# A change to a kernel

A Trainium2 kernel in raw Bass. Each change is traced through the code before it is run; then its result is given, and at the end why.

## The inputs

The reference program's inputs, by name, type and shape:

~~~text
x: float32 [3125, 256]
src: int32 [50000]
dst: int32 [50000]
L0_gnn_W_in: float32 [256, 256]
L0_gnn_b_in: float32 [256]
L0_gnn_W_out: float32 [256, 256]
L0_gnn_b_out: float32 [256]
L1_gnn_W0: float32 [256, 256]
L1_gnn_att_src0: float32 [1, 8, 32]
L1_gnn_att_dst0: float32 [1, 8, 32]
L1_gnn_b0: float32 [256]
L1_gnn_W1: float32 [64, 256]
L1_gnn_att_src1: float32 [1, 1, 64]
L1_gnn_att_dst1: float32 [1, 1, 64]
L1_gnn_b1: float32 [64]
L2_gnn_W: float32 [256, 256]
L2_gnn_att_src: float32 [4, 64]
L2_gnn_att_dst: float32 [4, 64]
L2_gnn_bias: float32 [256]
L3_gnn_weight: float32 [256, 256]
L3_gnn_attn_l: float32 [4, 64]
L3_gnn_attn_r: float32 [4, 64]
~~~

## The kernel

This version passes the check below. Parts that the changes do not touch are left out, as marked.

~~~python
import concourse.bass as bass
from concourse import mybir
from contextlib import ExitStack
F32 = mybir.dt.float32
I32 = mybir.dt.int32
ALU = mybir.AluOpType
ACT = mybir.ActivationFunctionType
AX = mybir.AxisListType
DVE_ENGINE = mybir.EngineType.DVE
PE_ENGINE = mybir.EngineType.PE
N, D, E = 3125, 256, 50000
P = 128
NT = -(-N // P)
NPAD = NT * P
NLAST = N - (NT - 1) * P
ET = -(-E // P)
# ... lines 17 to 22 stand in the diff
TG = -(-ET // P)
PADF = 4096.0
RUN = -(-E // P)
RUNPAD = -(-RUN // 8) * 8
MRING = 7
MTURNS = RUNPAD // (MRING * HALF)
assert MTURNS * MRING * HALF == RUNPAD
RLAST = E - (P - 1) * RUN
MAXH = 8
SW = D + 2 * MAXH
KSTEPS = 6
BIG = 3.0e38
EPS_LN = 1e-5
CH = 5
def gnn_kernel(nc, x_in, src_in, dst_in, win, b_in, wout, b_out, w0, as0, ad0, b0,
               w2, as2, ad2, b2, w3, al3, ar3, out):
    ctx = ExitStack()
    with ctx:
        def sb(name, shape, dt=F32):
            return ctx.enter_context(nc.sbuf_tensor(name, shape, dt))
        def pb(name, shape, dt=F32):
            return ctx.enter_context(nc.psum_tensor(name, shape, dt))
        phase_sems = []
        def sem(name):
            s = nc.alloc_semaphore(name=name)
            phase_sems.append(s)
            return s
        def end_phase():
            nc.clear_and_free_semaphores(phase_sems)
            nc.all_engine_barrier()
            phase_sems.clear()
        def dram(name, shape, dt=F32):
            return nc.dram_tensor(name, shape, dt, kind="Internal").ap()
        t_term = dram("t_term", (NPAD, D))
        t_h1 = dram("t_h1", (NPAD, D + 8))
        t_h2 = dram("t_h2", (NPAD, D + 4))
        t_h3 = dram("t_h3", (NPAD, D + 4))
        t_as1 = dram("t_as1", (NPAD, 8))
        t_as2 = dram("t_as2", (NPAD, 4))
        t_al3 = dram("t_al3", (NPAD, 4))
        t_mx1 = dram("t_mx1", (P * RUN, 8))
        t_mx2 = dram("t_mx2", (P * RUN, 4))
        def rows(t):
            return t.rearrange("(b p) d -> p b d", p=P)
        x = sb("x", [P, NT, D])
        feat = sb("feat", [P, NT * SW])
        acc = sb("acc", [P, NT * SW])
        total = sb("total", [P, NT, D])
        tmp = sb("tmp", [P, NT * D])
        feat3 = feat[:, :].rearrange("p (b w) -> p b w", w=SW)
        acc3 = acc[:, :].rearrange("p (b w) -> p b w", w=SW)
        tmp3 = tmp[:, :].rearrange("p (b d) -> p b d", d=D)
        weights = sb("weights", [P, 5, 2, D])
        wraw = sb("wraw", [P, 3, 2, D])
# ... lines 77 to 83 stand in the diff
        node_ad3 = node_ad[:, :].rearrange("p (b w) -> p b w", w=2 * MAXH)
        wself = sb("wself", [P, NT, MAXH])
        mx = sb("mx", [P, NT, MAXH])
        idx_ring = sb("idx_ring", [P, MRING * HALF], I32)
        small_ring = sb("small_ring", [P, MRING, HALF * MAXH])
        step_src = sb("step_src", [P, TABLE], I32)
        step_dst = sb("step_dst", [P, TABLE])
        step_tile = sb("step_tile", [1, TABLE], I32)
        run_src = sb("run_src", [P, RUNPAD], I32)
        run_cut = sb("run_cut", [P, RUN])
        head_src = sb("head_src", [P, NT], I32)
        head_dst = sb("head_dst", [P, NT], I32)
        last_edge = sb("last_edge", [P, NT], I32)
        no_edge = sb("no_edge", [P, NT])
        deg = sb("deg", [P, NT])
        invdeg = sb("invdeg", [P, NT])
        stat = sb("stat", [P, 4, NT])
        kinv = sb("kinv", [P, KSTEPS])
        ident = sb("ident", [P, P])
        ones = sb("ones", [P, P])
        lower = sb("lower", [P, P])
        iota_n = sb("iota_n", [P, P])
        carry = sb("carry", [P, 4, P])
        psum_a = pb("psum_a", [P, 4, 512])
        psum_t = pb("psum_t", [P, 2, 512])
        psum_e = pb("psum_e", [P, 2, 512])
        acc_i = acc[:, :].bitcast(I32)
        tmp_i = tmp[:, :].bitcast(I32)
        raw_i = acc_i[:, 0:2 * TG * P].rearrange("p (k g e) -> p k g e", k=2, g=TG)
        raw_f = acc[:, 1024:1024 + 2 * TG * P].rearrange("p (k g e) -> p k g e", k=2, g=TG)
        SPAD = NT - 1 + TG * P + P
        src_t = acc[:, 2048:2048 + SPAD]
        dst_t = acc[:, 2048 + SPAD:2048 + 2 * SPAD]
        thr = acc[:, 4096:4096 + NT - 1]
        cmp = acc[:, 4200:4200 + (NT - 1) * TG].rearrange("p (b g) -> p b g", g=TG)
        cnt = acc[:, 4400:4400 + NT - 1]
        first_step = acc[:, 4450:4450 + NT - 1]
        bnum = acc[:, 4500:4500 + NT]
# ... lines 122 to 144 left out
        with nc.Block() as block:
            @block.sync
            def _(sp):
                sp.wait_ge(pads_set, 5)
                for k, a in enumerate((src_in, dst_in)):
                    full = (TG - 1) * P
                    sp.dma_start(raw_i[:, k, 0:TG - 1, :],
                                 a[0:full * P].rearrange("(g p e) -> p g e", p=P, e=P)).then_inc(rows_loaded, 16)
                    r = E // P - full
                    sp.dma_start(raw_i[0:r, k, TG - 1, :],
                                 a[full * P:(full + r) * P].rearrange("(p e) -> p e", e=P)).then_inc(rows_loaded, 16)
                    sp.dma_start(raw_i[r:r + 1, k, TG - 1, 0:E % P],
                                 a[E - E % P:E].rearrange("(p e) -> p e", p=1)).then_inc(rows_loaded, 16)
                whole = (P - 1) * RUN
                for dest, a, shift in ((run_src, src_in, 0), (cur_i, dst_in, 0)):
                    sp.dma_start(dest[0:P - 1, 0:RUN],
                                 a[0:whole].rearrange("(p e) -> p e", e=RUN)).then_inc(runs_loaded, 16)
                    sp.dma_start(dest[P - 1:P, 0:RLAST],
                                 a[whole:E].rearrange("(p e) -> p e", p=1)).then_inc(runs_loaded, 16)
                sp.dma_start(prev_i[0:1, 1:RUN], dst_in[0:RUN - 1].rearrange("(p e) -> p e", p=1)).then_inc(runs_loaded, 16)
                sp.dma_start(prev_i[1:P - 1, :], dst_in[RUN - 1:whole - 1].rearrange("(p e) -> p e", e=RUN)).then_inc(runs_loaded, 16)
                sp.dma_start(prev_i[P - 1:P, 0:RLAST], dst_in[whole - 1:E - 1].rearrange("(p e) -> p e", p=1)).then_inc(runs_loaded, 16)
            @block.scalar
            def _(act):
# ... lines 169 to 176 left out
                for k, a in enumerate((b_in, b_out, b0, b2)):
                    act.dma_start(bias[:, k, :], a.rearrange("(a n) -> a n", a=1).to_broadcast([P, D])).then_inc(v_loaded, 16)
                for k, a in enumerate((as0, ad0, as2, ad2, al3, ar3)):
                    act.dma_start(att[:, k, :], a.rearrange("(a n) -> a n", a=1).to_broadcast([P, D])).then_inc(v_loaded, 16)
                act.wait_ge(x_loaded, 32)
                act.wait_ge(v_loaded, 192)
                for w in range(3):
                    act.wait_ge(w_turned, w + 1)
                    nc.scalar.copy(weights[:, w, :, :], psum_a[:, w, :].rearrange("p (k n) -> p k n", k=2)).then_inc(w_copied, 1)
            @block.gpsimd
            def _(pool):
# ... lines 188 to 192 left out
                nc.gpsimd.memset(ident[:, :], 0.0).then_inc(pool_step, 1)
                nc.gpsimd.memset(lower[:, :], 1.0).then_inc(pool_step, 1)
                nc.gpsimd.memset(ones[:, :], 1.0).then_inc(pool_step, 1)
                nc.gpsimd.memset(acc[:, 2048:2048 + 2 * SPAD], 0.0).then_inc(pool_step, 1)
# ... lines 197 to 202 left out
                for s in range(RING * HALF):
                    nc.gpsimd.memset(msg[:, s, D:D + 1], 1.0).then_inc(consts_set, 1)
            @block.tensor
            def _(pe):
                pe.wait_ge(consts_set, 2 + RING * HALF)
                pe.wait_ge(w_loaded, 48)
                for w in range(3):
                    for k in range(2):
                        for j in range(2):
                            last = nc.tensor.transpose(psum_a[:, w, k * D + j * P:k * D + (j + 1) * P],
                                                       wraw[:, w, j, k * P:(k + 1) * P], ident[:, :])
                    last.then_inc(w_turned, 1)
                pe.wait_ge(rows_float, 1)
                for k in range(2):
                    for g in range(TG):
                        last = nc.tensor.transpose(psum_t[:, k, g * P:(g + 1) * P], raw_f[:, k, g, :], ident[:, :])
                    last.then_inc(rows_turned, 1)
                pe.wait_ge(counted, 1)
                nc.tensor.matmul(psum_e[:, 0, 0:NT - 1], ones[:, :], cnt, start=True, stop=True).then_inc(cnt_summed, 1)
            @block.vector
            def _(dve):
                done = [0]
                def link(ins):
                    done[0] += 1
                    ins.then_inc(setup_chain, 1)
# ... lines 228 to 235 left out
                link(V.tensor_scalar(thr, siota[:, 1:NT], float(P), None, ALU.mult))
# ... lines 237 to 239 left out
                nc.vector.tensor_scalar(hit[:, 0:1], bnum[:, 0:1], 1.0, None, ALU.mult).then_inc(rows_float, 1)
                link(V.tensor_tensor(cmp, raw_f[:, 1, :, P - 1].unsqueeze(1).to_broadcast([P, NT - 1, TG]),
                                     thr.unsqueeze(2).to_broadcast([P, NT - 1, TG]), ALU.is_lt))
                V.tensor_reduce(cnt, cmp, AX.X, ALU.add).then_inc(counted, 1)
                dve.wait_ge(cnt_summed, 1)
                link(V.tensor_tensor(first_step, psum_e[:, 0, 0:NT - 1], bnum[:, 1:NT], ALU.add))
                link(V.memset(bstep, 0.0))
                for b in range(NT - 1):
                    link(V.scalar_tensor_tensor(out=bstep, in0=siota, scalar=first_step[:, b:b + 1], in1=bstep,
                                                op0=ALU.is_ge, op1=ALU.add))
                link(V.tensor_copy(step_tile[0:1, :], bstep[0:1, :]))
                dve.wait_ge(rows_turned, 2)
                V.tensor_copy(src_t[:, NT - 1:NT - 1 + TG * P], psum_t[:, 0, :])
                V.memset(dst_t[:, NT - 1 + TG * P:SPAD], PADF)
                link(V.tensor_copy(dst_t[:, NT - 1:NT - 1 + TG * P], psum_t[:, 1, :]))
                V.tensor_copy(head_src[:, :], psum_t[:, 0, 0:NT])
                V.tensor_copy(head_dst[:, :], psum_t[:, 1, 0:NT])
                V.memset(fsrc, 0.0)
                link(V.tensor_scalar(step_dst[:, :], bstep, -float(P), None, ALU.mult))
                for b in range(NT):
                    lo = NT - 1 - b
                    for table, sink in ((src_t, fsrc), (dst_t, step_dst[:, :])):
                        link(V.scalar_tensor_tensor(out=hit, in0=bstep, scalar=float(b), in1=table[:, lo:lo + TABLE],
                                                    op0=ALU.is_equal, op1=ALU.mult))
                        link(V.tensor_tensor(sink, sink, hit, ALU.add))
# ... lines 265 to 267 left out
                link(V.tensor_scalar(run_cut[:, :], run_cut[:, :], -BIG, None, ALU.mult))
                V.memset(acc[:, 0:16], 0.0).then_inc(tables_ready, 1)
                dve.wait_ge(tables_ready, 1)
        def project(name, source, w):
# ... lines 272 to 276 left out
            gate = sem(name + "_gate")
            stage = acc[:, 0:CH * D]
            xt = acc[:, CH * D:2 * CH * D]
            turn = psum_t[:, :, :].rearrange("p a b -> p (a b)")
            prod = psum_a[:, :, :].rearrange("p a b -> p (a b)")[:, 0:CH * D]
            src_flat = source[:, :, :].rearrange("p b d -> p (b d)")
            turn_e = psum_e[:, 0, 0:D]
            with nc.Block() as block:
                @block.scalar
                def _(act):
                    with act.Fori(0, NT // CH) as c:
                        nc.scalar.copy(stage, src_flat[:, bass.ds(c * (CH * D), CH * D)]).then_inc(staged, 1)
                        act.wait_ge(turned, c + 1)
                        nc.scalar.copy(xt[:, 0:4 * D], turn).then_inc(copied, 1)
                        nc.scalar.copy(xt[:, 4 * D:5 * D], turn_e).then_inc(copied, 1)
                        act.wait_ge(product, c + 1)
                        act.sem_inc(gate, 1)
                        for t in range(CH):
                            nc.scalar.copy(feat[:, bass.ds(c * (CH * SW) + t * SW, D)],
                                           prod[:, t * D:(t + 1) * D]).then_inc(stored, 1)
                @block.tensor
                def _(pe):
                    with pe.Fori(0, NT // CH) as c:
                        pe.wait_ge(staged, c + 1)
                        for t in range(CH):
                            for k in range(2):
                                at = (2 * t + k) * P
                                o = turn[:, at:at + P] if t < 4 else turn_e[:, at - 8 * P:at - 7 * P]
                                last = nc.tensor.transpose(o, stage[:, at:at + P], ident[:, :])
                        last.then_inc(turned, 1)
                        pe.wait_ge(copied, c * 2 + 2)
                        for t in range(CH):
                            for k in range(2):
                                last = nc.tensor.matmul(prod[:, t * D:(t + 1) * D], xt[:, (2 * t + k) * P:(2 * t + k + 1) * P],
                                                        weights[:, w, k, :], start=(k == 0), stop=(k == 1))
                        last.then_inc(product, 1)
                        pe.wait_ge(stored, c * CH + CH)
        def edge_pass(name, table, heads, passes):
            width = D + heads if heads else D
            W = D + heads if heads else D + 1
            fetched = [sem(f"{name}_fetched{a}") for a in range(RING)]
            idx_copied = sem(name + "_e_idx_copied")
            gate = sem(name + "_e_gate")
            oh_ready = sem(name + "_e_oh_ready")
            t_done = sem(name + "_e_t_done")
            oht_ready = sem(name + "_e_oht_ready")
            ex_done = sem(name + "_e_ex_done")
            z_ready = sem(name + "_e_z_ready")
            w_ready = sem(name + "_e_w_ready")
            wm_ready = sem(name + "_e_wm_ready")
            agg_done = sem(name + "_e_agg_done")
            acc_done = sem(name + "_e_acc_done")
            chain = sem(name + "_e_chain")
# ... lines 330 to 420 stand in the diff
                    def copy_indices(g, a):
# ... lines 422 to 428 stand in the diff
                        with act.Fori(1, TURNS) as i:
                            for a in range(RING):
                                g = RING * i + a
# ... lines 432 to 530 stand in the diff
                        ECH = 4
                        V.tensor_copy(deg[:, :], acc3[:, :, D]).then_inc(chain, 1)
                        dve.wait_ge(chain, r * ECH + 1)
                        V.tensor_scalar(invdeg[:, :], deg[:, :], 1.0, None, ALU.max).then_inc(chain, 1)
                        dve.wait_ge(chain, r * ECH + 2)
                        V.reciprocal(invdeg[:, :], invdeg[:, :]).then_inc(chain, 1)
# ... lines 537 to 547 stand in the diff
        project("in", x, 0)
        end_phase()
        c0 = sem("c0")
        e0_ready = sem("e0_ready")
        e0_done = sem("e0_done")
        h0_ready = sem("h0_ready")
        h0_stored = sem("h0_stored")
        with nc.Block() as block:
            @block.vector
            def _(dve):
                V = nc.vector
                V.tensor_tensor(feat3[:, :, 0:D], feat3[:, :, 0:D],
                                bias[:, 0, :].unsqueeze(1).to_broadcast([P, NT, D]), ALU.add).then_inc(e0_ready, 1)
                dve.wait_ge(e0_done, 1)
                V.tensor_scalar(tmp[:, :], tmp[:, :], 1.0, None, ALU.add).then_inc(c0, 1)
                dve.wait_ge(c0, 1)
                V.reciprocal(tmp[:, :], tmp[:, :]).then_inc(c0, 1)
                dve.wait_ge(c0, 2)
                V.tensor_tensor(total[:, :, :], feat3[:, :, 0:D], tmp3, ALU.mult).then_inc(h0_ready, 1)
            @block.scalar
            def _(act):
                act.wait_ge(e0_ready, 1)
                nc.scalar.activation(tmp3, feat3[:, :, 0:D], ACT.Exp, scale=-1.0).then_inc(e0_done, 1)
            @block.sync
            def _(sp):
                sp.wait_ge(h0_ready, 1)
                sp.dma_start(rows(t_term), total[:, :, :]).then_inc(h0_stored, 16)
                sp.wait_ge(h0_stored, 16)
# ... lines 576 to 578 left out
        def norm_steps(link, ask_act, y):
            V = nc.vector
            link(V.tensor_reduce(stat[:, 0, :], y, AX.X, ALU.add))
            link(V.tensor_scalar(stat[:, 1, :], stat[:, 0, :], 1.0 / D, None, ALU.mult))
            ask_act(V.tensor_tensor(y, y, stat[:, 1, :].unsqueeze(2).to_broadcast([P, NT, D]), ALU.subtract))
            link(V.tensor_reduce(stat[:, 2, :], tmp3, AX.X, ALU.add))
            ask_act(V.tensor_scalar(stat[:, 3, :], stat[:, 2, :], 1.0 / D, EPS_LN, ALU.mult, ALU.add))
            link(V.reciprocal(stat[:, 0, :], stat[:, 3, :]))
            link(V.tensor_tensor(x[:, :, :], y, stat[:, 0, :].unsqueeze(2).to_broadcast([P, NT, D]), ALU.mult))
        def finish(name, kind, nh=0, bias_row=0):
            chain = sem(name + "_chain")
# ... lines 590 to 592 left out
            with nc.Block() as block:
                @block.vector
                def _(dve):
                    V = nc.vector
                    n = [0, 0]
                    def link(ins):
                        n[0] += 1
                        ins.then_inc(chain, 1)
                        dve.wait_ge(chain, n[0])
                    def ask_act(ins):
                        n[1] += 1
                        ins.then_inc(asked, 1)
                        dve.wait_ge(answered, n[1])
                    y = total[:, :, :]
                    if kind == "linear":
                        link(V.tensor_tensor(y, feat3[:, :, 0:D], bias[:, 1, :].unsqueeze(1).to_broadcast([P, NT, D]), ALU.add))
                    elif kind in ("elu", "relu"):
                        link(V.tensor_scalar(mx[:, :, 0:nh], acc3[:, :, D:D + nh], 1e-16, None, ALU.add))
                        link(V.reciprocal(mx[:, :, 0:nh], mx[:, :, 0:nh]))
                        for h in range(nh):
                            c = D // nh
                            V.tensor_tensor(y[:, :, h * c:(h + 1) * c], acc3[:, :, h * c:(h + 1) * c],
                                            mx[:, :, h:h + 1].to_broadcast([P, NT, c]), ALU.mult).then_inc(chain, 1)
                        n[0] += nh
                        dve.wait_ge(chain, n[0])
                        link(V.tensor_tensor(y, y, bias[:, bias_row, :].unsqueeze(1).to_broadcast([P, NT, D]), ALU.add))
                        if kind == "elu":
                            ask_act(V.tensor_scalar(tmp3, y, 0.0, None, ALU.min))
                            link(V.scalar_tensor_tensor(out=y, in0=y, scalar=0.0, in1=tmp3, op0=ALU.max, op1=ALU.add))
                            link(V.tensor_scalar(y, y, -1.0, None, ALU.add))
                        else:
                            link(V.tensor_scalar(y, y, 0.0, None, ALU.max))
                    else:
                        zz = mx[:, :, 0:nh]
                        c = D // nh
                        link(V.tensor_tensor(zz, zz, acc3[:, :, D:D + nh], ALU.add))
                        link(V.scalar_tensor_tensor(out=zz, in0=zz, scalar=0.01, in1=zz, op0=ALU.mult, op1=ALU.max))
                        link(V.tensor_reduce(stat[:, 0, :], zz, AX.X, ALU.max))
                        ask_act(V.tensor_tensor(zz, zz, stat[:, 0, :].unsqueeze(2).to_broadcast([P, NT, nh]), ALU.subtract))
                        link(V.tensor_reduce(stat[:, 1, :], zz, AX.X, ALU.add))
                        link(V.reciprocal(stat[:, 1, :], stat[:, 1, :]))
                        link(V.tensor_tensor(zz, zz, stat[:, 1, :].unsqueeze(2).to_broadcast([P, NT, nh]), ALU.mult))
                        for h in range(nh):
                            V.tensor_tensor(tmp3[:, :, h * c:(h + 1) * c], acc3[:, :, h * c:(h + 1) * c],
                                            mx[:, :, h:h + 1].to_broadcast([P, NT, c]), ALU.mult).then_inc(chain, 1)
                        n[0] += nh
                        dve.wait_ge(chain, n[0])
                        link(V.tensor_tensor(tmp3[:, :, 0:2 * c], tmp3[:, :, 0:2 * c], tmp3[:, :, 2 * c:4 * c], ALU.add))
                        link(V.tensor_tensor(tmp3[:, :, 0:c], tmp3[:, :, 0:c], tmp3[:, :, c:2 * c], ALU.add))
# ... lines 642 to 647 left out
                    V.memset(stat[:, 1, :], 0.0).then_inc(asked, 1)
                @block.scalar
                def _(act):
# ... lines 651 to 662 left out
                    nc.scalar.activation(stat[:, 3, :], stat[:, 3, :], ACT.Sqrt).then_inc(answered, 1)
# ... lines 664 to 668 left out
        def coefficients(name, nh, att_s, att_d, t_feat, t_score, right_in_table=False):
            chain = sem(name + "_cf_chain")
# ... lines 671 to 675 left out
            with nc.Block() as block:
                @block.vector
                def _(dve):
                    V = nc.vector
                    n = [0]
                    def link(ins):
                        n[0] += 1
                        ins.then_inc(chain, 1)
                        dve.wait_ge(chain, n[0])
# ... lines 685 to 687 left out
                    V.tensor_copy(feat3[:, :, D:D + nh], dst_score if right_in_table else src_score).then_inc(ready, 1)
                @block.sync
                def _(sp):
                    sp.wait_ge(ready, 1)
                    sp.dma_start(rows(t_feat), feat3[:, :, 0:D + nh]).then_inc(stored, 16)
                    sp.dma_start(rows(t_score), mx[:, :, 0:nh]).then_inc(stored, 16)
                    sp.wait_ge(stored, 32)
        def maxima(name, nh, t_score, t_mx):
            fetched = [sem(f"{name}_mf{a}") for a in range(MRING)]
            idx_copied = sem(name + "_m_idx")
            gate = sem(name + "_m_gate")
            gate_dve = sem(name + "_m_gate_dve")
            moved = sem(name + "_m_moved")
            chain = sem(name + "_m_chain")
# ... lines 702 to 716 left out
            with nc.Block() as block:
                @block.gpsimd
                def _(pool):
                    def group(i, a):
                        pool.wait_ge(idx_copied, i * MRING + a + 1)
                        pool.sem_inc(gate, 1)
                        for k in range(HALF):
                            s = a * HALF + k
                            pool.indirect_dma_start(
                                out=small_ring[:, a, k * nh:(k + 1) * nh], out_offset=None, in_=t_score[:, :],
                                in_offset=bass.IndirectOffsetOnAxis(ap=idx_ring[:, s:s + 1], axis=0)
                            ).then_inc(fetched[a], 16)
# ... lines 729 to 732 left out
                    for b in range(NT):
                        pool.indirect_dma_start(
                            out=mx[:, b, 0:nh], out_offset=None, in_=t_mx[:, :],
                            in_offset=bass.IndirectOffsetOnAxis(ap=last_edge[:, b:b + 1], axis=0)).then_inc(got, 16)
                @block.sync
                def _(sp):
                    sp.wait_ge(scores_ready, 1)
                    sp.dma_start(t_mx.rearrange("(p j) h -> p (j h)", p=P), scan_s).then_inc(stored, 16)
                    sp.wait_ge(stored, 16)
                @block.tensor
                def _(pe):
                    pe.wait_ge(scanned, 1)
                    nc.tensor.transpose(psum_e[0:nh, 0, 0:P], carry[:, 0, 0:nh], ident[:, :])
                    nc.tensor.transpose(psum_e[0:nh, 1, 0:P], carry[:, 1, 0:nh], ident[:, :]).then_inc(turned, 1)
                    pe.wait_ge(carried, 1)
                    nc.tensor.transpose(psum_a[:, 0, 0:nh], carry[0:nh, 2, 0:P], ident[0:nh, 0:nh]).then_inc(back, 1)
                @block.scalar
                def _(act):
                    def copy_indices(i, a):
                        nc.scalar.copy(idx_ring[:, a * HALF:(a + 1) * HALF],
                                       run_src[:, bass.ds((i * MRING + a) * HALF, HALF)]).then_inc(idx_copied, 1)
                    for a in range(MRING):
                        copy_indices(0, a)
                    with act.Fori(1, MTURNS) as i:
                        for a in range(MRING):
                            act.wait_ge(moved, (i - 1) * MRING + a + 1)
                            act.sem_inc(gate, 1)
# ... lines 760 to 763 left out
                def _(dve):
                    V = nc.vector
                    n = [0]
                    def link(ins):
                        n[0] += 1
                        ins.then_inc(chain, 1)
                        dve.wait_ge(chain, n[0])
                    with dve.Fori(0, MTURNS) as i:
                        for a in range(MRING):
                            dve.wait_ge(fetched[a], (i + 1) * 16 * HALF)
                            dve.sem_inc(gate_dve, 1)
# ... lines 775 to 777 left out
                    for h in range(nh):
                        V.tensor_tensor_scan(scan3[:, :, h], run_cut[:, :], edge3[:, 0:RUN, h], -BIG,
                                             ALU.add, ALU.max).then_inc(chain, 1)
                    n[0] += nh
                    dve.wait_ge(chain, n[0])
                    link(V.tensor_reduce(stat[:, 0, 0:1], run_cut[:, :], AX.X, ALU.min))
                    link(V.tensor_copy(carry[:, 0, 0:nh], scan3[:, RUN - 1, :]))
                    V.tensor_copy(carry[:, 1, 0:nh], stat[:, 0, 0:1].to_broadcast([P, nh])).then_inc(scanned, 1)
# ... lines 786 to 788 left out
                    V.tensor_tensor_scan(carry[0:nh, 2, 1:P], carry[0:nh, 3, 0:P - 1], psum_e[0:nh, 0, 0:P - 1], -BIG,
                                         ALU.add, ALU.max).then_inc(carried, 1)
                    dve.wait_ge(back, 1)
                    link(V.tensor_copy(stat[:, 1, 0:nh], psum_a[:, 0, 0:nh]))
                    for h in range(nh):
                        V.tensor_tensor_scan(scan3[:, :, h], run_cut[:, :], edge3[:, 0:RUN, h], stat[:, 1, h:h + 1],
                                             ALU.add, ALU.max).then_inc(chain, 1)
                    n[0] += nh
                    dve.wait_ge(chain, n[0])
                    V.memset(stat[:, 2, :], 0.0).then_inc(scores_ready, 1)
# ... lines 799 to 807 left out
                    V.tensor_tensor(wself[:, :, 0:nh], wself[:, :, 0:nh], node_ad3[:, :, 8:8 + nh], ALU.subtract).then_inc(asked, 1)
                    dve.wait_ge(answered, 1)
                    c = D // nh
                    for h in range(nh):
                        V.tensor_tensor(acc3[:, :, h * c:(h + 1) * c], feat3[:, :, h * c:(h + 1) * c],
                                        wself[:, :, h:h + 1].to_broadcast([P, NT, c]), ALU.mult).then_inc(chain, 1)
                    n[0] += nh
                    link(V.tensor_copy(acc3[:, :, D:D + nh], wself[:, :, 0:nh]))
        def last_edges():
            chain = sem("le_chain")
            summed = sem("le_summed")
            with nc.Block() as block:
                @block.tensor
                def _(pe):
                    nc.tensor.matmul(psum_a[:, 0, 0:NT], lower[:, :], deg[:, :], start=True, stop=True).then_inc(summed, 1)
                    nc.tensor.matmul(psum_a[:, 1, 0:NT], ones[:, :], deg[:, :], start=True, stop=True).then_inc(summed, 1)
                @block.vector
                def _(dve):
                    V = nc.vector
                    n = [0]
                    def link(ins):
                        n[0] += 1
                        ins.then_inc(chain, 1)
                        dve.wait_ge(chain, n[0])
# ... lines 832 to 873 left out
        with nc.Block() as block:
            @block.gpsimd
            def _(pool):
                for b in range(NT):
                    pool.indirect_dma_start(out=acc3[:, b, 0:D + 4], out_offset=None, in_=t_h3[:, :],
                                            in_offset=bass.IndirectOffsetOnAxis(ap=head_dst[:, b:b + 1], axis=0)).then_inc(top_got, 16)
                    pool.indirect_dma_start(out=mx[:, b, 0:4], out_offset=None, in_=t_al3[:, :],
                                            in_offset=bass.IndirectOffsetOnAxis(ap=head_src[:, b:b + 1], axis=0)).then_inc(top_got, 16)
# ... lines 882 to 905 left out
~~~

## The check

Each version is built for the chip and then run in the instruction-level simulator with its race detector on. The run must end, and the outputs must be finite and agree with the reference within bounds. A version can fail by a data race, a semaphore race, a deadlock, NaN or inf, wrong values, a read of memory that it has not written, or a refusal by the build. The simulator fills memory that was never written with NaN and refuses most reads of bytes that still belong to an earlier tile.

## Change 1, to the kernel above

~~~diff
--- before.py
+++ after.py
@@ -17,6 +17,7 @@
 STEPS = ET + NT - 1
 HALF = 4
 RING = 4
+AHEAD = 3
 TURNS = -(-STEPS // (RING * HALF))
 GROUPS = RING * TURNS
 TABLE = (GROUPS + RING) * HALF
@@ -77,7 +78,7 @@
         bias = sb("bias", [P, 4, D])
         att = sb("att", [P, 6, D])
         msg = sb("msg", [P, RING * HALF, SW])
-        onehot = sb("onehot", [P, 2, HALF, P])
+        onehot = sb("onehot", [P, RING, HALF, P])
         onehot_t = sb("onehot_t", [P, 2, HALF, P])
         z = sb("z", [P, 2, HALF, MAXH])
         node_ad = sb("node_ad", [P, NT * 2 * MAXH])
@@ -330,91 +331,100 @@
             term_ready = sem(name + "_e_term_ready")
             table_ready = sem(name + "_e_table_ready")
             acc_clear = sem(name + "_e_acc_clear")
+            pass_open = sem(name + "_e_pass_open")
             total_added = sem(name + "_e_total_added")
             NSTEP = GROUPS * HALF
-            why = "the tables are built with tiles in this range"
-            def tile_of(engine, g, k):
-                return nc.values_load(step_tile[0:1, bass.ds(g * HALF + k, 1)], engines=(engine,),
-                                      min_val=0, max_val=NT - 1, skip_runtime_bounds_check_because=why)
+            OHS = GROUPS + AHEAD
+            EC = NT // CH
+            def tiles_of(engine, regs, g):
+                engine.reg_load(regs, step_tile[0:1, bass.ds(g * HALF, HALF)])
+                return [engine.snap(r, min_val=0, max_val=NT - 1) for r in regs]
             def loop_passes(eng, body):
                 if passes == 1:
                     body(0)
                 else:
                     with eng.Fori(0, passes) as r:
                         body(r)
+            def loop_groups(eng, group):
+                for a in range(RING):
+                    group(0, a, True)
+                with eng.Fori(1, TURNS) as i:
+                    for a in range(RING):
+                        group(i, a, False)
             with nc.Block() as block:
                 if not heads:
                     @block.sync
                     def _(sp):
                         def one(r):
-                            sp.wait_ge(term_ready, r + 1)
-                            sp.dma_start(rows(table), feat3[:, :, 0:D]).then_inc(table_ready, 16)
+                            for c in range(EC):
+                                sp.wait_ge(term_ready, r * EC + c + 1)
+                                sp.dma_start(rows(table)[:, c * CH:(c + 1) * CH, :],
+                                             feat3[:, c * CH:(c + 1) * CH, 0:D]).then_inc(table_ready, 16)
                         loop_passes(sp, one)
-                        sp.wait_ge(table_ready, 16 * passes)
+                        sp.wait_ge(table_ready, 16 * EC * passes)
                 @block.gpsimd
                 def _(pool):
                     def one(r):
-                        def group(i, a):
-                            g = RING * i + a
-                            pool.wait_ge(idx_copied, r * GROUPS + g + 1)
-                            pool.sem_inc(gate, 1)
-                            for k in range(HALF):
-                                s = a * HALF + k
-                                pool.indirect_dma_start(
-                                    out=msg[:, s, 0:width], out_offset=None, in_=table[:, :],
-                                    in_offset=bass.IndirectOffsetOnAxis(ap=idx_ring[:, s:s + 1], axis=0)
-                                ).then_inc(fetched[a], 16)
+                        if not heads:
+                            nc.gpsimd.memset(acc[:, :], 0.0).then_inc(acc_clear, 1)
                         with pool.Fori(0, TURNS) as i:
                             for a in range(RING):
-                                group(i, a)
-                        if passes > 1:
-                            pool.wait_ge(table_ready, r * 16 + 16)
+                                pool.wait_ge(idx_copied, r * GROUPS + RING * i + a + 1)
+                                pool.sem_inc(gate, 1)
+                                for k in range(HALF):
+                                    s = a * HALF + k
+                                    pool.indirect_dma_start(
+                                        out=msg[:, s, 0:width], out_offset=None, in_=table[:, :],
+                                        in_offset=bass.IndirectOffsetOnAxis(ap=idx_ring[:, s:s + 1], axis=0)
+                                    ).then_inc(fetched[a], 16)
+                        if not heads:
+                            pool.wait_ge(term_ready, r * EC + EC)
+                            pool.wait_ge(table_ready, (r * EC + EC) * 16)
+                            pool.sem_inc(gate, 1)
                     loop_passes(pool, one)
                 @block.tensor
                 def _(pe):
+                    regs = [pe.alloc_register(f"{name}_pe_tile{k}") for k in range(HALF)]
+                    def turn(g, a):
+                        pe.wait_ge(oh_ready, g + 1)
+                        for k in range(HALF):
+                            last = nc.tensor.transpose(psum_t[:, a % 2, k * P:(k + 1) * P], onehot[:, a, k, :], ident[:, :])
+                        last.then_inc(t_done, 1)
+                    def expand(g, a, tiles):
+                        pe.wait_ge(oht_ready, g + 1)
+                        for k in range(HALF):
+                            last = nc.tensor.matmul(psum_e[:, a % 2, k * 16:(k + 1) * 16], onehot_t[:, a % 2, k, :],
+                                                    node_ad[:, bass.ds(tiles[k] * 16, 16)], start=True, stop=True)
+                        last.then_inc(ex_done, 1)
                     def one(r):
-                        def turn(g, b):
-                            pe.wait_ge(oh_ready, r * (GROUPS + 1) + g + 1)
-                            for k in range(HALF):
-                                last = nc.tensor.transpose(psum_t[:, b, k * P:(k + 1) * P], onehot[:, b, k, :], ident[:, :])
-                            last.then_inc(t_done, 1)
-                        def expand(g, b):
-                            pe.wait_ge(oht_ready, g + 1)
-                            for k in range(HALF):
-                                tile = tile_of(PE_ENGINE, g, k)
-                                last = nc.tensor.matmul(psum_e[:, b, k * 16:(k + 1) * 16], onehot_t[:, b, k, :],
-                                                        node_ad[:, bass.ds(tile * 16, 16)], start=True, stop=True)
-                            last.then_inc(ex_done, 1)
                         def group(i, a, first):
                             g = RING * i + a
                             if heads:
-                                if not (first and a == 0):
-                                    pe.wait_ge(oht_ready, g)
-                                turn(g + 1, (a + 1) % 2)
+                                tiles = tiles_of(pe, regs, g + AHEAD - 1)
+                                pe.wait_ge(z_ready, g + AHEAD - 2)
+                                expand(g + AHEAD - 1, (a + AHEAD - 1) % RING, tiles)
                                 pe.wait_ge(wm_ready, g + 1)
                             else:
-                                pe.wait_ge(oh_ready, r * (GROUPS + 1) + g + 1)
+                                pe.wait_ge(oh_ready, r * OHS + g + 1)
                                 pe.wait_ge(fetched[a], (r * TURNS + i + 1) * (16 * HALF))
                             for k in range(HALF):
-                                s = a * HALF + k
                                 if not (first and a == 0):
                                     pe.wait_ge(acc_done, r * NSTEP + (g - 1) * HALF + k + 1)
-                                nc.tensor.matmul(psum_a[:, k, 0:W], onehot[:, a % 2, k, :], msg[:, s, 0:W],
+                                nc.tensor.matmul(psum_a[:, k, 0:W], onehot[:, a, k, :], msg[:, a * HALF + k, 0:W],
                                                  start=True, stop=True).then_inc(agg_done, 1)
                             if heads:
-                                if not (first and a == 0):
-                                    pe.wait_ge(z_ready, g)
-                                expand(g + 1, (a + 1) % 2)
+                                pe.wait_ge(oht_ready, g + AHEAD - 1)
+                                turn(g + AHEAD, (a + AHEAD) % RING)
                         if heads:
                             turn(0, 0)
-                            expand(0, 0)
-                        elif passes > 1:
-                            pe.wait_ge(acc_clear, r + 1)
-                        for a in range(RING):
-                            group(0, a, True)
-                        with pe.Fori(1, TURNS) as i:
-                            for a in range(RING):
-                                group(i, a, False)
+                            turn(1, 1)
+                            expand(0, 0, tiles_of(pe, regs, 0))
+                            turn(2, 2)
+                            tiles = tiles_of(pe, regs, 1)
+                            expand(1, 1, tiles)
+                        else:
+                            pe.wait_ge(pass_open, r + 1)
+                        loop_groups(pe, group)
                     loop_passes(pe, one)
                 @block.scalar
                 def _(act):
@@ -422,7 +432,7 @@
                         nc.scalar.copy(idx_ring[:, a * HALF:(a + 1) * HALF],
                                        step_src[:, bass.ds(g * HALF, HALF)]).then_inc(idx_copied, 1)
                     def indices_only(r):
-                        act.wait_ge(acc_clear, r + 1)
+                        act.wait_ge(pass_open, r + 1)
                         act.sem_inc(gate, 1)
                         for a in range(RING):
                             copy_indices(a, a)
@@ -432,99 +442,94 @@
                                 act.wait_ge(agg_done, r * NSTEP + (g - RING + 1) * HALF)
                                 act.sem_inc(gate, 1)
                                 copy_indices(g, a)
-                    def copy_turned(g, b):
+                    def copy_turned(g, a):
                         act.wait_ge(t_done, g + 1)
-                        nc.scalar.copy(onehot_t[:, b, :, :].rearrange("p k e -> p (k e)"),
-                                       psum_t[:, b, :]).then_inc(oht_ready, 1)
-                    def group(i, a, first):
-                        g = RING * i + a
+                        nc.scalar.copy(onehot_t[:, a % 2, :, :].rearrange("p k e -> p (k e)"),
+                                       psum_t[:, a % 2, :]).then_inc(oht_ready, 1)
+                    def exp(g, a):
                         act.wait_ge(z_ready, g + 1)
                         nc.scalar.activation(msg[:, a * HALF:(a + 1) * HALF, D:D + heads], z[:, a % 2, :, 0:heads],
                                              ACT.Exp).then_inc(w_ready, 1)
-                        if not (first and a == 0):
-                            act.wait_ge(ex_done, g)
-                        copy_turned(g + 1, (a + 1) % 2)
+                    def group(i, a, first):
+                        g = RING * i + a
+                        exp(g + 1, (a + 1) % RING)
+                        act.wait_ge(ex_done, g + AHEAD - 1)
+                        copy_turned(g + AHEAD, (a + AHEAD) % RING)
                         if not (first and a == 0):
                             act.wait_ge(agg_done, g * HALF)
                             act.sem_inc(gate, 1)
                             copy_indices(g - 1 + RING, (a - 1) % RING)
                     if not heads:
-                        if passes == 1:
-                            indices_only(0)
-                        else:
-                            with act.Fori(0, passes) as r:
-                                indices_only(r)
+                        loop_passes(act, indices_only)
                     else:
                         for a in range(RING):
                             copy_indices(a, a)
                         copy_turned(0, 0)
-                        for a in range(RING):
-                            group(0, a, True)
-                        with act.Fori(1, TURNS) as i:
-                            for a in range(RING):
-                                group(i, a, False)
+                        copy_turned(1, 1)
+                        act.wait_ge(ex_done, 1)
+                        copy_turned(2, 2)
+                        exp(0, 0)
+                        loop_groups(act, group)
                 @block.vector
                 def _(dve):
                     V = nc.vector
                     ZCH = 3
+                    regs = [dve.alloc_register(f"{name}_dve_tile{k}") for k in range(HALF)]
+                    def scores(g, turn, a):
+                        dve.wait_ge(fetched[a], (turn + 1) * (16 * HALF))
+                        dve.wait_ge(ex_done, g + 1)
+                        ex = psum_e[:, a % 2, 0:HALF * 16].rearrange("p (k w) -> p k w", w=16)
+                        zz = z[:, a % 2, :, 0:heads]
+                        V.tensor_tensor(zz, msg[:, a * HALF:(a + 1) * HALF, D:D + heads],
+                                        ex[:, :, 0:heads], ALU.add).then_inc(chain, 1)
+                        dve.wait_ge(chain, g * ZCH + 1)
+                        V.scalar_tensor_tensor(out=zz, in0=zz, scalar=0.2, in1=zz,
+                                               op0=ALU.mult, op1=ALU.max).then_inc(chain, 1)
+                        dve.wait_ge(chain, g * ZCH + 2)
+                        V.tensor_tensor(zz, zz, ex[:, :, 8:8 + heads], ALU.subtract).then_inc(chain, 1)
+                        dve.wait_ge(chain, g * ZCH + 3)
+                        V.tensor_scalar(zz, zz, 0.0, None, ALU.min).then_inc(z_ready, 1)
+                    def weigh(g, a):
+                        dve.wait_ge(w_ready, g + 1)
+                        m = msg[:, a * HALF:(a + 1) * HALF, 0:D].rearrange("p k (h c) -> p k h c", h=heads)
+                        w = msg[:, a * HALF:(a + 1) * HALF, D:D + heads].unsqueeze(3).to_broadcast(
+                            [P, HALF, heads, D // heads])
+                        V.tensor_tensor(m, m, w, ALU.mult).then_inc(wm_ready, 1)
+                    def make_onehot(g, a):
+                        V.tensor_tensor(onehot[:, a, :, :], iota_n[:, :].unsqueeze(1).to_broadcast([P, HALF, P]),
+                                        step_dst[:, bass.ds(g * HALF, HALF)].unsqueeze(2).to_broadcast([P, HALF, P]),
+                                        ALU.is_equal).then_inc(oh_ready, 1)
                     def one(r):
-                        def make_onehot(g, b, k):
-                            ins = V.tensor_scalar(onehot[:, b, k, :], iota_n[:, :], step_dst[:, bass.ds(g * HALF + k, 1)],
-                                                  None, ALU.is_equal)
-                            if k == HALF - 1:
-                                ins.then_inc(oh_ready, 1)
-                        def add_step(g, k, tile, nothing_before=False):
+                        def add(g, k, tile, nothing_before=False):
                             if not nothing_before:
                                 dve.wait_ge(acc_done, r * NSTEP + g * HALF + k)
                             dve.wait_ge(agg_done, r * NSTEP + g * HALF + k + 1)
                             at = acc[:, bass.ds(tile * SW, W)]
                             V.tensor_tensor(at, at, psum_a[:, k, 0:W], ALU.add).then_inc(acc_done, 1)
-                        def scores(g, i, a):
-                            dve.wait_ge(fetched[a], (i + 1) * (16 * HALF))
-                            dve.wait_ge(ex_done, g + 1)
-                            ex = psum_e[:, a % 2, 0:HALF * 16].rearrange("p (k w) -> p k w", w=16)
-                            zz = z[:, a % 2, :, 0:heads]
-                            V.tensor_tensor(zz, msg[:, a * HALF:(a + 1) * HALF, D:D + heads],
-                                            ex[:, :, 0:heads], ALU.add).then_inc(chain, 1)
-                            dve.wait_ge(chain, g * ZCH + 1)
-                            V.scalar_tensor_tensor(out=zz, in0=zz, scalar=0.2, in1=zz,
-                                                   op0=ALU.mult, op1=ALU.max).then_inc(chain, 1)
-                            dve.wait_ge(chain, g * ZCH + 2)
-                            V.tensor_tensor(zz, zz, ex[:, :, 8:8 + heads], ALU.subtract).then_inc(chain, 1)
-                            dve.wait_ge(chain, g * ZCH + 3)
-                            V.tensor_scalar(zz, zz, 0.0, None, ALU.min).then_inc(z_ready, 1)
-                        def weigh(g, a):
-                            dve.wait_ge(w_ready, g + 1)
-                            m = msg[:, a * HALF:(a + 1) * HALF, 0:D].rearrange("p k (h c) -> p k h c", h=heads)
-                            w = msg[:, a * HALF:(a + 1) * HALF, D:D + heads].unsqueeze(3).to_broadcast(
-                                [P, HALF, heads, D // heads])
-                            V.tensor_tensor(m, m, w, ALU.mult).then_inc(wm_ready, 1)
                         def group(i, a, first):
                             g = RING * i + a
                             adds = not (first and a == 0)
                             if adds:
-                                tiles = [tile_of(DVE_ENGINE, g - 1, k) for k in range(HALF)]
-                            if heads:
-                                scores(g, i, a)
-                            for k in range(HALF):
-                                if adds:
-                                    add_step(g - 1, k, tiles[k], first and a == 1 and k == 0)
-                                make_onehot(g + 1, (a + 1) % 2, k)
+                                tiles = tiles_of(dve, regs, g - 1)
                             if heads:
                                 weigh(g, a)
-                        if passes > 1:
-                            V.memset(acc[:, :], 0.0).then_inc(acc_clear, 1)
+                                scores(g + 1, i + 1 if a == RING - 1 else i, (a + 1) % RING)
+                            if adds:
+                                for k in range(HALF):
+                                    add(g - 1, k, tiles[k], first and a == 1 and k == 0)
+                            make_onehot(g + AHEAD, (a + AHEAD) % RING)
+                        if not heads:
+                            V.memset(stat[:, 0, 0:1], 0.0).then_inc(pass_open, 1)
+                        for g in range(AHEAD):
+                            make_onehot(g, g)
+                        if heads:
+                            scores(0, 0, 0)
+                        else:
                             dve.wait_ge(acc_clear, r + 1)
+                        loop_groups(dve, group)
+                        tiles = tiles_of(dve, regs, GROUPS - 1)
                         for k in range(HALF):
-                            make_onehot(0, 0, k)
-                        for a in range(RING):
-                            group(0, a, True)
-                        with dve.Fori(1, TURNS) as i:
-                            for a in range(RING):
-                                group(i, a, False)
-                        tiles = [tile_of(DVE_ENGINE, GROUPS - 1, k) for k in range(HALF)]
-                        for k in range(HALF):
-                            add_step(GROUPS - 1, k, tiles[k])
+                            add(GROUPS - 1, k, tiles[k])
                         dve.wait_ge(acc_done, r * NSTEP + NSTEP)
                         if heads:
                             return
@@ -537,11 +542,13 @@
                         dve.wait_ge(chain, r * ECH + 3)
                         V.tensor_scalar(invdeg[:, :], invdeg[:, :], kinv[:, bass.ds(r, 1)], None, ALU.mult).then_inc(chain, 1)
                         dve.wait_ge(chain, r * ECH + 4)
-                        V.tensor_tensor(feat3[:, :, 0:D], acc3[:, :, 0:D],
-                                        invdeg[:, :].unsqueeze(2).to_broadcast([P, NT, D]), ALU.mult).then_inc(term_ready, 1)
-                        dve.wait_ge(term_ready, r + 1)
+                        for c in range(EC):
+                            b = slice(c * CH, (c + 1) * CH)
+                            V.tensor_tensor(feat3[:, b, 0:D], acc3[:, b, 0:D],
+                                            invdeg[:, b].unsqueeze(2).to_broadcast([P, CH, D]), ALU.mult).then_inc(term_ready, 1)
+                        dve.wait_ge(term_ready, r * EC + EC)
                         V.tensor_tensor(total[:, :, :], total[:, :, :], feat3[:, :, 0:D], ALU.add).then_inc(total_added, 1)
-                        dve.wait_ge(table_ready, r * 16 + 16)
+                        dve.wait_ge(table_ready, (r * EC + EC) * 16)
                         dve.wait_ge(total_added, r + 1)
                     loop_passes(dve, one)
         end_phase()
~~~

### Trace

1. The diff, hunk by hunk.
 - `AHEAD = 3` is added; it feeds `OHS` and the indices `g + AHEAD`.
 - `onehot` grows from 2 to RING = 4 slots.
 - `pass_open`, `OHS`, `EC`, `tiles_of` and `loop_groups` are new. The table store is split into EC = 5 DMAs on `table_ready`.
 - Pool: memset of `acc` with `acc_clear`, inlined gathers, and end-of-pass waits when `not heads`.
 - PE: `turn` three groups ahead and `expand` two ahead, touching `psum_t`, `psum_e`, `psum_a`, `onehot_t`.
 - ACT: `exp(g + 1)` and `copy_turned(g + AHEAD)`.
 - DVE: `weigh(g)`, `scores(g + 1, ...)`, the adds of g-1, and one wide `make_onehot(g + AHEAD)`. The term product is split into five.

2. Constants. NT = 25, ET = 391, STEPS = 415, TURNS = 26, GROUPS = 104, TABLE = 432, NSTEP = 416, OHS = 107, EC = 5. The furthest `make_onehot` is group 106, columns 424 to 427. The furthest PE tile load is group 105, columns 420 to 423. Both lie below 432, and the setup loops write all TABLE columns. Indices stay in bounds.

3. Space. `onehot` goes from 4096 to 8192 bytes per partition. The large buffers are 25600 (x), 27200, 27200, 25600, 25600, 10240, 6144, 4096, 6144, 17408, 8192 and 4096, which is 187520. The small ones (z 256, node_ad 1600, wself and mx 1600, rings 1008, step tables 5184, run tables 3132, node vectors 600, stat and kinv 424, four squares 2048, carry 2048) add 17900. The sum is 205420 of about 212992 bytes, so it fits with over 7 KiB left. PSUM is still 4 + 2 + 2 banks.

4. New operands. `make_onehot` is a DVE `tensor_tensor` over [P, 4, 128], both inputs in SBUF starting at partition 0, so the different-quadrant hang in the Trainium skill's VectorE page does not arise. The Pool memset targets `acc` in SBUF, which GpSimd may write. `reg_load(regs, ...)` fills four registers whose snapped values are used before the next load. The printed lines give no register limit.

5. Pass without heads: can Pool clear `acc` too early? At the end of pass r Pool waits `term_ready` at 5r+5, which follows every DVE read of `acc` in that pass. DVE waits `acc_clear` at r+1 before its first add. ACT and PE wait `pass_open` at r+1, raised only after DVE has met `agg_done`, `term_ready` and `table_ready` of the previous pass. At r = 0 the earlier phase ends in a barrier. The clear is ordered on both sides.

6. Split store. `sp.wait_ge(term_ready, r * EC + c + 1)` precedes chunk c, and DVE, a strict FIFO, produces the chunks in order into disjoint columns of `feat`. Five DMAs share `table_ready`, but the waits ask for (5r+5)*16, the full count of all five: 80 at r = 0, 480 at r = 5. No partial count is used. Pool also meets that count before the next gathers, and the store itself follows all `agg_done`, thus all gathers of the old table. This holds.

7. One-hot ring without heads. Each pass raises `oh_ready` 3 + 104 = 107 times, matching OHS. `make_onehot(g + 3)` writes slot (g+3)%4, last used by group g-1; DVE has just waited `agg_done` for all four k of g-1 in `add`. At g = 0 it writes slot 3, and in later passes its readers are already complete. PE waits `r * OHS + g + 1`. This closes. `psum_a` bank k is rewritten only after `acc_done` at (g-1)*4+k+1.

8. Heads, prologue. PE: turn 0 (bank 0), turn 1 (bank 1), expand 0 after `oht_ready` 1, turn 2 (bank 0, already copied out), expand 1 after `oht_ready` 2. ACT copies 0 and 1, waits `ex_done` 1, then copies 2 over `onehot_t[0]`, which expand 0 has read, and runs exp 0 after `z_ready` 1. DVE makes one-hots 0 to 2 and runs scores 0 after `ex_done` 1. No cycle appears.

9. Heads, group g = 50. PE expand 52 overwrites `psum_e` bank 0 after `z_ready` 51, that is after scores 50 read it. Turn 53 overwrites `psum_t` bank 1 after `oht_ready` 52, copy of 51. ACT copy 53 overwrites `onehot_t[1]` after `ex_done` 52, expand 51. DVE weigh 50 needs exp 50 from ACT group 49, and scores 51 needs expand 51 from PE group 49. PE group 50 needs DVE group 50 and ACT group 49; ACT group 50 needs PE and DVE group 50. The order is acyclic in the middle.

10. Do the gathers keep up? Scores 51 needs the gather of group 51. Its indices are copied by ACT in group 48, `copy_indices(g - 1 + RING, ...)`, after `agg_done` 48*4. Available.

11. Last trip, i = 25, a = 3, g = 103. PE expand 105 and turn 106 have their counterparts: one-hot 106 is made by DVE after its adds, and copies 105 and 106 by ACT. DVE, after `weigh(103, 3)`, runs `scores(g + 1, i + 1 if a == RING - 1 else i, (a + 1) % RING)`, which is `scores(104, 26, 0)`. Who fetches group 104?

12. `scores` begins with `dve.wait_ge(fetched[a], (turn + 1) * (16 * HALF))`: `fetched[0]` must reach 27 * 64 = 1728. The only increments of `fetched[0]` are Pool's `.then_inc(fetched[a], 16)` inside `with pool.Fori(0, TURNS) as i`: 26 turns * 4 gathers * 16 = 1664. With heads, the lines after that loop are skipped by `if not heads`. ACT does copy indices for groups 104 to 106, yet Pool never issues those gathers. The wait is 64 short for ever.

13. Could the loop bound mean something else? `loop_groups` uses `Fori(1, TURNS)` and Pool `Fori(0, TURNS)`, with the same upper bound, so DVE still asks for one turn more than Pool supplies. The old code called `scores(g, i, a)` for the current group and stopped at 26 * 64.

14. Consequences. DVE never issues the adds of group 102, so PE stays at `acc_done` for its group 103 matmuls. ACT stays at `z_ready` 105 in exp 104. The phase cannot reach its end on any schedule.

15. Weighing. The pass without heads comes first and shows no fault: its clear, its store and its rings are ordered. Every pass with heads, the attention layers for which `t_h1` and `t_h2` exist, hits the unmet wait in its last group. The `edge_pass` calls are left out, but the head-only semaphores and tables leave no doubt of their use. The forecast is a hang: DVE waiting for `fetched[0]` at 1728 while it stops at 1664.

Verdict before the run: it deadlocks (chance of passing: 3 in 100).

### Result

The version deadlocked.

~~~text
DeadlockException: Deadlock detected!
simulate(): machine quiescent with 10 timeline(s) still parked — deadlock:
  The program has branches, so an instruction said to be still to come may never run.
  Core 0: DVE is stuck at I-3904 (EventSemaphore, just before kernel.py:483): gat1_fetched0 (Sem100) is 1664 and must be >= 1728. Everything found on this core that adds to it has run; PL I-2620 (DMACopy, kernel.py:376) is the last in program order.
  Core 0: SP is stuck at I-4032 (EventSemaphore): barrier_Pool_Activation_PE_DVE_SP_release (Sem97) is 0 and must be >= 1. PL I-4035 (EventSemaphore, just before kernel.py:52) would add 4, but comes 1 instruction after I-4034, where PL is stuck; 21 more instructions would add to it.
  Core 0: PL is stuck at I-4034 (EventSemaphore, just before kernel.py:52): barrier_Pool_Activation_PE_DVE_SP_gather (Sem96) is 1 and must be >= 4. PE I-4027 (Drain) would add 1, but comes 15 instructions after I-3256, where PE is stuck; 86 more instructions would add to it.
  Core 0: PE is stuck at I-3256 (Matmult, kernel.py:413): gat1_e_acc_done (Sem114) is 408 and must be >= 409. DVE I-3659 (TensorTensor, kernel.py:508) adds 1 on each pass of its loop, and DVE is stuck in that loop at I-3904; 19 more instructions would add to it.
  Core 0: ACT is stuck at I-3391 (Activation, kernel.py:451): gat1_e_z_ready (Sem110) is 104 and must be >= 105. DVE I-3654 
~~~

## Trying a fix

Step 12 found this fault: the message's `gat1_fetched0`, 1664 against DVE's 1728, is its 64 missing increments. Pool must issue group 104's four gathers. Supplying them leaves the order of DVE, ACT and PE intact; dropping `scores(104)` would also require changing ACT's `exp(104)`.

~~~diff
--- before.py
+++ after.py
@@ -378,4 +378,12 @@
                                         in_offset=bass.IndirectOffsetOnAxis(ap=idx_ring[:, s:s + 1], axis=0)
                                     ).then_inc(fetched[a], 16)
+                        if heads:
+                            pool.wait_ge(idx_copied, GROUPS + 1)
+                            pool.sem_inc(gate, 1)
+                            for k in range(HALF):
+                                pool.indirect_dma_start(
+                                    out=msg[:, k, 0:width], out_offset=None, in_=table[:, :],
+                                    in_offset=bass.IndirectOffsetOnAxis(ap=idx_ring[:, k:k + 1], axis=0)
+                                ).then_inc(fetched[0], 16)
                         if not heads:
                             pool.wait_ge(term_ready, r * EC + EC)
~~~

ACT's 105th index copy is group 104's, made after `agg_done` 404, so ring slot 0 is free when Pool gathers into it. Four gathers raise `fetched[0]` to 1728, and DVE waits for them all. The risks are the indices in columns 416 to 419, likely valid padding from left-out setup lines, and a later fault in the remaining layers. Both look small, since group 103 already gathers one padding step. Chance of passing: 88 in 100.

The patched version passed the check.

The pass confirms that group 104's gathers meet `scores(104, 26, 0)` and that no later layer fails, in the simulator; the patched version was not run on a chip. It cures the fault and keeps the whole change, but each head pass now gathers, scores and exponentiates a group that is never summed. That the padding indices are valid was a guess at left-out setup lines; the pass agrees with it.

## Why change 1 failed

The deciding rule is arithmetic in the code: a wait for at least a count is met only if the increments that can run, inside the producer's loop or outside it, add up to that count. Before the change DVE scored the current group, so its turns and Pool's ended together. A chip would hang too: the Trainium skill's page on debugging hangs lists unsatisfiable semaphore waits as a cause (not run).

The trace in hindsight. The forecast was right, by the true cause. Steps 11 and 12 decided it, and step 14's stuck places for PE and ACT match the message.

Step 12 is false in "ACT does copy indices for groups 104 to 106": in the failing version ACT's group 103 calls `exp(104)` before `copy_indices(106, 2)` and parks there, so the copies reach 105. Step 11 is false in "one-hot 106 is made by DVE after its adds, and copies 105 and 106 by ACT": DVE parks before `make_onehot(106, 2)`, and ACT's `copy_turned` stops at 105. With group 104 fetched, these are reached.

Step 2's claim about all TABLE columns and step 15's "comes first" rest partly on left-out lines. The pass of the patched version settles the doubts of steps 3 to 10 for the simulator only.

To carry over. When a software pipeline moves a consumer ahead, evaluate its semaphore wait for the last group and compare it with the total that the producer can add; if the total is short, either supply the missing increments with their work or drop the call and guard every stage that depends on it.
